# A change to a kernel

A Trainium2 kernel in raw Bass. Each change is traced through the code before it is run; then its result is given, and at the end why.

## The inputs

The reference program's inputs, by name, type and shape:

~~~text
x: float32 [1024, 768]
src: int32 [16384]
dst: int32 [16384]
L0_gnn_W1: float32 [768, 6144]
L0_gnn_a_src1: float32 [8, 768]
L0_gnn_a_dst1: float32 [8, 768]
L0_gnn_b1: float32 [6144]
L0_gnn_W2: float32 [6144, 768]
L0_gnn_a_src2: float32 [1, 768]
L0_gnn_a_dst2: float32 [1, 768]
L0_gnn_b2: float32 [768]
L1_gnn_W: float32 [768, 768]
L1_gnn_b: float32 [768]
~~~

## The kernel

This version passes the check below. Parts that the changes do not touch are left out, as marked.

~~~python
from contextlib import ExitStack
import concourse.bass as bass
from concourse import mybir
P = 128
F32 = mybir.dt.float32
F32R = mybir.dt.float32r
F16 = mybir.dt.float16
BF16 = mybir.dt.bfloat16
I32 = mybir.dt.int32
U8 = mybir.dt.uint8
U16 = mybir.dt.uint16
ALU = mybir.AluOpType
ACT = mybir.ActivationFunctionType
SLOPE = 0.2
EPS_DEN = 1e-16
EPS_LN = 1e-5
FAR = -1e38
XS = 1024.0
DIGIT = 4096
START = 16
def f32(ap):
    return ap.bitcast(F32)
# ... lines 23 to 27 left out
def network(nc, env):
# ... lines 29 to 32 left out
    N, D = x.shape
    E = src.shape[0]
    H = a_s1.shape[0]
    NT, KT = N // P, D // P
    HALF = N // 2
    DT = HALF // P
    CH = E // P
    CG = DIGIT // P
    NG = CH // CG
    RING = 8
    S = START
    assert CH == CG * NG and 2 * KT * H == CG * (NG - 1) and NT == 8 and KT == 6 and CG == 32
    with ExitStack() as ctx:
        def sb(name, shape, dt):
            return ctx.enter_context(nc.sbuf_tensor(name, shape, dt))
        sem = Sems(nc, ctx)
        ps = ctx.enter_context(nc.psum_tensor("ps", [P, 8, 512], F32))
# ... lines 50 to 55 stand in the diff
        work = sb("work", [P, 6, HALF], F32)
        a2 = sb("a2_rows", [P, 2, D], F32)
        xh = sb("xh", [P, NT, D], F16)
        xl = sb("xl", [P, NT, D], F16)
# ... lines 60 to 65 left out
        ones16 = sb("ones16", [P, P], F16)
# ... lines 67 to 70 left out
        b1u = sb("b1u", [P, 2, 8], F32)
        ta = sb("ta", [P, 2, HALF], F32)
        tb = sb("tb", [P, 2, HALF], F32)
# ... lines 74 to 76 left out
        rden = sb("rden", [P, HALF], F32)
        psum_high = sb("p_sums_high", [P, HALF], F32R)
        psum_low = sb("p_sums_low", [P, HALF], F32R)
        zt, ut, et = (work[:, 2 * i:2 * i + 2, :] for i in range(3))
        with ExitStack() as counting:
# ... lines 82 to 87 left out
            src_hot = early("src_hot", [P, RING, N], F16)
            iota = early("iota", [P, N], F16)
            wv = early("wv", [P, KT, D], F32)
            arow = early("arow", [P, 2, 2, D], F32)
            dst_hot = early("dst_hot", [P, RING, HALF], F16)
        ph, pl = [], []
        for i in range(2):
# ... lines 95 to 110 stand in the diff
        with ExitStack() as early_tail:
            def over(name, shape, dt):
                return early_tail.enter_context(nc.sbuf_tensor(name, shape, dt))
            over("pad_e0", [P, FIRST_TENANT + 54592], U8)
            hraw = over("h2_first_half", [P, DT, D], F32)
            over("pad_e1", [P, 12288], U8)
            mask2 = [over(f"mask2_{n}", [P, NT, HALF], BF16) for n in ("second", "first")][::-1]
        with ExitStack() as tail:
            def over(name, shape, dt):
                return tail.enter_context(nc.sbuf_tensor(name, shape, dt))
            over("pad_t0", [P, FIRST_TENANT], U8)
            h2h = [over("h2_high0", [P, DT, D + 2], F32R)]
            h2l = [over("h2_low0", [P, DT, D + 2], F32R)]
            over("pad_t1", [P, 3328], U8)
# ... lines 125 to 146 left out
        with ExitStack() as last_tail:
# ... lines 148 to 159 left out
            over("pad_g3", [P, 6208], U8)
            wgr = over("wg_raw", [P, 2, D], F32)
        clo = ct[:].bitcast(F16)
        def flat(ap):
            letters = "abcd"[:len(ap.shape) - 1]
            return ap.rearrange(f"p {' '.join(letters)} -> p ({' '.join(letters)})") if len(letters) > 1 else ap
        near = digits[:].bitcast(BF16)
        square = as_row[:].bitcast(BF16).rearrange("p (r n) -> p r n", n=HALF)
        lrow = flat(psums[:])[0:2 * H, :]
        edge_f = flat(ta[:])[:, 0:7 * CH].rearrange("p (c e) -> p c e", e=CH)
        edge_i = rden[:].bitcast(I32)[:, 0:2 * CH].rearrange("p (c e) -> p c e", e=CH)
        dst_low = rden[:].bitcast(I32)[:, 2 * CH:3 * CH]
        stat = flat(tb[:])[:, 0:9 * NT].rearrange("p (c t) -> p c t", t=NT)
# ... lines 173 to 178 stand in the diff
            return xT_front[:, k, :] if k < 4 else xT_back[:, k - 4, :]
        s_edges = sem("edges_loaded")
        s_x = sem("x_loaded")
        s_b1 = sem("b1_loaded")
        s_w = [sem(f"w_tile_loaded{k}") for k in range(KT)]
        s_a = [sem(f"a_rows_loaded{i}") for i in range(2)]
        s_const = sem("constants_made")
# ... lines 186 to 193 left out
        s_low = sem("low_digits")
# ... lines 195 to 212 left out
        s_addhi = sem("second_half_counts_added")
        s_near2 = sem("second_half_near_made")
# ... lines 215 to 220 stand in the diff
        m_rows = sem("logit_rows_stored")
        m_mask = sem("mask_half_loaded")
        m_a2 = sem("a2_rows_loaded")
# ... lines 224 to 247 left out
        m_zl = sem("z_low_done")
        m_w1 = [sem(f"w1_loaded{i}") for i in range(2)]
        m_w2 = [sem(f"w2_loaded{i}") for i in range(2)]
        m_w1h, m_w1l = sem("w1_high_done"), sem("w1_low_done")
        m_w2h, m_w2l = sem("w2_high_done"), sem("w2_low_done")
# ... lines 253 to 257 left out
        m_hh = sem("h_high_done")
        m_hl = sem("h_low_done")
        m_o = sem("h2_added")
        m_keep = sem("h2_half_copied")
# ... lines 262 to 275 left out
        t_raw = sem("h2_second_half_kept")
# ... lines 277 to 318 left out
        W2v = W2.rearrange("(c p) d -> p c d", p=P)
# ... lines 320 to 325 left out
        def counter(eng, u0):
            cache = {}
            def at(j, per, n):
                if isinstance(u0, int):
                    return (u0 + j) * per + n + S
                if per not in cache:
                    cache[per] = eng.snap(u0 * per)
                return cache[per] + (j * per + n + S)
            return at
# ... lines 335 to 414 left out
        def sync_tail(sp):
            sp.wait_ge(m_a2, 32)
# ... lines 417 to 445 left out
        def sp_pair(sp, u0):
            at = counter(sp, u0)
            for j in range(2):
                u = reg(sp, u0 + j)
                w1_at, w2_at, p_at, sum_at, last, max_at, spread_at = plan(u)
                if isinstance(u, int) and u == 0:
                    sp.wait_ge(m_top, DT + S)
                    sp.dma_start(as_row[:], logit_rows[1:2, :].to_broadcast([P, N])).then_inc(m_as, 16)
# ... lines 454 to 467 left out
                for t in range(last + 1):
# ... lines 469 to 475 left out
                        spread_sources(sp)
# ... lines 477 to 482 stand in the diff
            sp.dma_start(edge_i[:, 1, :], dst.rearrange("(p c) -> p c", p=P)).then_inc(s_edges, 16)
            for h in range(H):
                if h >= 2:
                    sp.wait_ge(s_v, 2 * KT * (h - 1))
                for sd, a in enumerate((a_s1, a_d1)):
                    sp.dma_start(arow[:, h % 2, sd, :], a[h:h + 1, :].to_broadcast([P, D])).then_inc(s_a[h % 2], 16)
# ... lines 489 to 494 stand in the diff
                sp.sem_inc(s, S)
            for s in m_abr:
                sp.sem_inc(s, 16 + S)
# ... lines 498 to 512 stand in the diff
            for half in range(2):
# ... lines 514 to 517 left out
                if half == 0:
                    sp.wait_ge(m_keep, 6 + S)
                    sp.sem_inc(m_sp, 1)
                    sp.dma_start(h2_dram, work[:]).then_inc(m_store, 16)
# ... lines 522 to 524 left out
        def _(pool):
            pool.memset(half_col, 0.5 - 0.75 / DIGIT).then_inc(s_const, 1)
            pool.iota(iota[:], pattern=[[1, N]], base=0, channel_multiplier=0,
                      allow_small_or_imprecise_dtypes=True).then_inc(s_const, 1)
            pool.memset(ident[:], 0.0).then_inc(s_const, 1)
            pool.wait_ge(s_const, 3)
            pool.affine_select(out=ident[:], in_=ident[:], compare_op=ALU.not_equal, fill=1.0, base=0,
# ... lines 532 to 537 stand in the diff
            dve.wait_ge(s_high, NT * g + b + 1)
            if g == 0:
# ... lines 540 to 544 left out
            dve.scalar_tensor_tensor(out=out, in0=high, scalar=float(DIGIT), in1=ps[:, b, :], op0=ALU.mult,
                                     op1=ALU.add).then_inc(s_low, 1)
        def add_counts(dve, g, b, part):
            dve.wait_ge(s_low, NT * g + b + 1)
            if g >= 2:
                dve.wait_ge(s_add, NT * (g - 2) + b + 1)
            return dve.tensor_tensor(ct[:, b, part], ct[:, b, part], digits[:, b, part], ALU.add)
        def add_second_half(dve, b):
            dve.wait_ge(s_high, NT * (NG - 1) + b + 1)
            add_counts(dve, NG - 1, b, slice(HALF, N)).then_inc(s_addhi, 1)
        def averages(dve, n):
            if n == 0:
                dve.wait_ge(s_xsum, NT)
                dve.tensor_scalar(stat[:, 1, :], stat[:, 0, :], -1.0 / D, None, ALU.mult).then_inc(s_stat, 1)
# ... lines 559 to 577 left out
        def w_sum(dve, q):
# ... lines 579 to 582 left out
            if sd == 0:
                dve.wait_ge(s_w[k], 16 * (h + 1))
            if q >= 2:
                dve.wait_ge(s_v, q - 1)
            dve.tensor_tensor_reduce(v_junk[:, q % 2, :], wv[:, k, :], arow[:, h % 2, sd, :], 1.0, 0.0, ALU.mult,
                                     ALU.add, V[:, k, sd * H + h:sd * H + h + 1]).then_inc(s_v, 1)
        def count_edges(dve):
# ... lines 590 to 593 left out
            dve.tensor_scalar(edge_i[:, 0, :], edge_i[:, 1, :], HALF.bit_length() - 1, None,
                              ALU.logical_shift_right).then_inc(s_prep, 1)
            dve.wait_ge(s_prep, 3)
            dve.tensor_copy(edge_f[:, 1, :], dst_low).then_inc(s_prep, 1)
            dve.tensor_scalar(edge_f[:, 2, :], edge_i[:, 0, :], -float(DIGIT + 1), 1.0, ALU.mult,
                              ALU.add).then_inc(s_prep, 1)
            dve.wait_ge(s_const, 2)
            dve.wait_ge(s_prep, 5)
            def one_hots(c):
                slots_free(dve, c)
                if by_act(c):
                    dve.tensor_scalar(src_hot[:, c % RING, :], iota[:], edge_f[:, 0, c:c + 1], edge_f[:, 6, c:c + 1],
                                      ALU.is_equal, ALU.mult).then_inc(s_src, 1)
                else:
                    dve.tensor_scalar(src_hot[:, c % RING, :], iota[:], edge_f[:, 0, c:c + 1], None,
                                      ALU.is_equal).then_inc(s_src, 1)
                    dve.tensor_scalar(dst_hot[:, c % RING, :], iota[:, 0:HALF], edge_f[:, 1, c:c + 1],
                                      edge_f[:, 2, c:c + 1], ALU.is_equal, ALU.mult).then_inc(s_dst_v, 1)
# ... lines 612 to 659 left out
        def maxima_ab(dve, v, par):
# ... lines 661 to 670 left out
            dve.scalar_tensor_tensor(out=ab[par][:, 1, :], in0=ad, scalar=SLOPE, in1=top[:, 2, :],
                                     op0=ALU.mult, op1=ALU.subtract).then_inc(m_ab, 1)
# ... lines 673 to 683 left out
        def exponent_terms(dve, at, j, s, par, hv, first=False):
# ... lines 685 to 709 left out
        def exponent(dve, at, j, s, first=False, negated=False):
# ... lines 711 to 713 left out
        def weights(dve, at, j, s, tv, first=False):
            dve.wait_ge(m_exp, at(j, NT, s + 1))
            dve.tensor_tensor(slot(tb, s, first), slot(ta, s, first), ct[:, s, bass.ds(tv, HALF)],
                              ALU.mult).then_inc(m_p, 1)
        def weights_summed(dve, at, j, s, par):
# ... lines 719 to 727 left out
            dve.tensor_tensor(psums[:, par, :], before, tb[:, s % 2, :], ALU.add).then_inc(m_sum, 1)
        def weights_low(dve, at, j, s, par, first=False):
            dve.wait_ge(m_ph, at(j, NT, s + 1))
            dve.tensor_tensor(pl[par][:, s, :], slot(tb, s, first), ph[par][:, s, :], ALU.subtract)\
                .then_inc(m_pl, 1)
        def sum_low(dve, at, j, par):
            dve.wait_ge(m_sumhigh, at(j, 1, 1))
            dve.wait_ge(m_den, at(j, 1, 0))
            dve.tensor_tensor(psum_low[:], psums[:, par, :], f32(psum_high[:]), ALU.subtract)\
                .then_inc(m_sumlow, 1)
        def z_scaled(dve, at, j, k, source):
            dve.wait_ge(m_z, at(j, KT, k + 1))
            if k < 2:
                dve.wait_ge(m_zl, at(j, KT, 0))
                dve.wait_ge(m_rden, at(j, 1, 1))
            else:
                dve.wait_ge(m_zl, at(j, KT, k - 1))
# ... lines 745 to 759 stand in the diff
            dve.tensor_scalar(et[:, i % 2, :], ut[:, i % 2, :], 0.0, None, ALU.min).then_inc(m_neg, 1)
        def h_elu(dve, at, j, i):
            dve.wait_ge(m_eexp, at(j, KT, i + 1))
            dve.scalar_tensor_tensor(out=et[:, i % 2, :], in0=et[:, i % 2, :], scalar=-1.0, in1=ut[:, i % 2, :],
# ... lines 764 to 770 stand in the diff
            dve.wait_ge(m_as, 16 + S)
            for t in range(DT):
# ... lines 773 to 780 stand in the diff
                    exponent(dve, at, 0, s, first=True)
                if 1 <= s <= NT:
# ... lines 783 to 786 left out
                if s in (3, 5, 7, 9):
                    if s == 3:
                        dve.wait_ge(m_as, 32 + S)
                        dve.wait_ge(m_mkept, DT)
# ... lines 791 to 796 stand in the diff
                u = reg(dve, u0 + j)
                first = isinstance(u, int) and u == 0
# ... lines 799 to 803 left out
                for t in range(last + 1):
# ... lines 805 to 808 left out
                    if first and t == KT:
                        z_scaled(dve, at, j, 0, ps[:, 0, :])
                        exponent(dve, at, 1, 0, negated=True)
                        for n in range(KT):
                            if n + 1 < KT:
                                z_scaled(dve, at, j, n + 1, ps[:, n + 1, :])
                            z_low(dve, at, j, n)
                            if n == 0:
                                weights(dve, at, 1, 0, tv)
# ... lines 818 to 824 stand in the diff
                        dve.wait_ge(m_u, at(j, KT, -KT))
                        dve.tensor_copy(b1u[:, j, 0:KT], b1c[:, bass.ds(reg(dve, reg(dve, (u0 + j) % H) * KT), KT)])\
                            .then_inc(m_b1, 1)
                    if 0 <= k < KT and not first:
                        if k == 0:
                            dve.wait_ge(m_store, reg(dve, u // H) * 16 + S)
                        z_scaled(dve, at, j, k, bank[(k + 1) % 2])
                    if 0 <= i < KT:
                        h_negative(dve, at, j, i)
                    if t in w1_at and s is None:
                        w1_low(dve, at, j, w1_at[t])
# ... lines 836 to 868 left out
        def reduction(dve, kind, t):
# ... lines 870 to 872 left out
            if kind in ("as", "ad"):
                sd = ("as", "ad").index(kind)
                values = (hraw[:].rearrange("p t d -> p (t d)") if t < DT else flat(work[:]))
                dve.tensor_tensor_reduce(junk2[:, q % 2, :], values[:, t % DT * D:(t % DT + 1) * D], a2[:, sd, :], 1.0,
                                         0.0, ALU.mult, ALU.add, lc2[:, sd, t:t + 1]).then_inc(t_red, 1)
            else:
                n = ("first", "second").index(kind)
                row = ps[:, 5, :] if n == 1 and t < DT else asx[:]
                dve.tensor_tensor_reduce(junk2[:, q % 2, 0:HALF], mask2[n][:, t, :], row, 1.0, FAR,
                                         ALU.add, ALU.max, small2[:, n, t:t + 1]).then_inc(t_red, 1)
        def source_columns(dve, hf):
            c = slice(hf * DT, (hf + 1) * DT)
            dve.wait_ge(t_red, reduced("as", hf * DT + DT - 1))
            dve.tensor_scalar(lc2[:, 2, c], lc2[:, 0, c], -SLOPE, None, ALU.mult).then_inc(t_col, 1)
            dve.tensor_scalar(lc2[:, 3, c], lc2[:, 0, c], -1.0, None, ALU.mult).then_inc(t_col, 1)
        def score_maxima(dve, hf):
# ... lines 889 to 892 left out
            dve.tensor_tensor(small2[:, 3, c], small2[:, 2, c], lc2[:, 1, c], ALU.add).then_inc(t_small, 1)
            dve.wait_ge(t_small, 5 * hf + 2)
            dve.scalar_tensor_tensor(out=small2[:, 2, c], in0=small2[:, 3, c], scalar=SLOPE, in1=small2[:, 3, c],
                                     op0=ALU.mult, op1=ALU.max).then_inc(t_small, 1)
            dve.wait_ge(t_small, 5 * hf + 3)
            dve.scalar_tensor_tensor(out=ab2[hf][:, 1, :], in0=lc2[:, 1, c], scalar=SLOPE, in1=small2[:, 2, c],
                                     op0=ALU.mult, op1=ALU.subtract).then_inc(t_small, 1)
# ... lines 900 to 958 left out
        def x1_made(dve, t):
# ... lines 960 to 967 left out
            part = xt2[:, t, :].rearrange("p (b c) -> p b c", b=2)
# ... lines 969 to 1007 left out
        def vector_tail(dve):
# ... lines 1009 to 1060 left out
            dve.tensor_scalar(dinv[:, 0, :], root[:, 5, NT:2 * NT], XS, None, ALU.mult).then_inc(t_rs, 1)
            dve.tensor_scalar(dinv[:, 1, :], root[:, 5, NT:2 * NT], 1.0 / XS, None, ALU.mult).then_inc(t_rs, 1)
# ... lines 1063 to 1089 left out
            for t in range(NT):
                dve.tensor_tensor(xt2[:, t, :], xt2[:, t, :], b2row[:], ALU.add).then_inc(g_xb, 1)
            for k in range(KT):
                dve.wait_ge(g_wh, k + 1)
                dve.tensor_tensor(wgl[:, k, :], wgr[:, k % 2, :], f32(wgh[:, k, :]), ALU.subtract).then_inc(g_wl, 1)
            for n in range(2 * KT):
                hf, k = divmod(n, KT)
                dve.wait_ge(g_zh, n + 1)
                dve.tensor_tensor(z3l[:, k, hf * HALF:(hf + 1) * HALF], ps[:, k if hf == 0 else 6 + k % 2, :],
                                  f32(z3h[:, k, hf * HALF:(hf + 1) * HALF]), ALU.subtract).then_inc(g_zl, 1)
            for t in range(NT - 1):
                dve.wait_ge(g_o, t + 1)
                dve.wait_ge(g_xb, t + 1)
                part = xt2[:, t, :].rearrange("p (b c) -> p b c", b=2)
                dve.scalar_tensor_tensor(out=part, in0=ps[:, 2 * (t % 3):2 * (t % 3) + 2, 0:384],
                                         scalar=dinv[:, 1, t:t + 1], in1=part, op0=ALU.mult,
                                         op1=ALU.add).then_inc(g_y, 1)
            t = NT - 1
            for c in range(2):
                dve.wait_ge(g_o, t + c + 1)
                dve.wait_ge(g_xb, NT)
                part = xt2[:, t, c * 384:(c + 1) * 384]
                dve.scalar_tensor_tensor(out=part, in0=ps[:, 2 * (t % 3) + c, 0:384], scalar=dinv[:, 1, t:t + 1],
                                         in1=part, op0=ALU.mult, op1=ALU.add).then_inc(g_y, 1)
        @block.vector
        def _(dve):
            for s in (m_top, m_small, m_ab, m_terms, m_expo, m_p, m_pl, m_deneps, m_rden, m_zt, m_zl, m_w1l,
                      m_w2l, m_neg, m_elu, m_hl, m_keep, m_b1):
# ... lines 1118 to 1122 left out
            for half in range(2):
# ... lines 1124 to 1126 left out
                    dve_pair(dve, u0)
                if half == 0:
# ... lines 1129 to 1135 stand in the diff
            act.wait_ge(s_bank, NT * g + b + 1)
            if g >= 2:
                act.wait_ge(s_add, NT * (g - 2) + b + 1)
            out = ct[:, b, HALF:N] if g == 0 else digits[:, b, HALF:N]
            act.activation(out, ps[:, b, :], ACT.Relu, scale=-1.0 / DIGIT, bias=half_col).then_inc(s_high, 1)
        def square_of(act, n, c):
            if n >= 2:
                act.wait_ge(s_dst_a, n - 1)
            act.activation(square[:, n % 2, :], iota[:, 0:HALF], ACT.Square, bias=edge_f[:, 3, c:c + 1])\
                .then_inc(s_sq, 1)
        def target_hot(act, n, c):
            act.wait_ge(s_sq, n + 1)
# ... lines 1148 to 1154 stand in the diff
            for i, c in enumerate(chunks):
# ... lines 1156 to 1173 stand in the diff
                    act.activation(xt[:, n, :], xt[:, n, :], ACT.Identity, bias=stat[:, 1, n:n + 1]).then_inc(s_xc, 1)
                if n >= 1:
                    act.wait_ge(s_xc, n)
                    act.activation(xh[:, n - 1, :].bitcast(BF16), xt[:, n - 1, :], ACT.Square,
# ... lines 1178 to 1185 stand in the diff
                    act.activation(xt[:, n, :], xt[:, n, :], ACT.Relu, scale=stat[:, 8, n:n + 1]).then_inc(s_xr, 1)
# ... lines 1187 to 1210 stand in the diff
            act.activation(lc02[:].rearrange("p t c -> p (t c)"), columns, ACT.Copy, scale=SLOPE).then_inc(s_lc, 1)
            act.activation(b1c[:], ps[:, 6, P:P + H * KT], ACT.Copy).then_inc(s_lc, 1)
            act.wait_ge(s_lc, 3)
            for n, scale in enumerate((-1.0, -SLOPE)):
                act.activation(lcn[:, n, :], lc[:, :, 1:2].rearrange("p t o -> p (t o)"), ACT.Copy, scale=scale)\
                    .then_inc(s_lc, 1)
            act.activation(rden[:, HALF - 1:HALF], ident[:, 0:1], ACT.Exp)
        def second_terms(act, s):
            at = counter(act, 1)
            if s >= 2:
                act.wait_ge(m_p, at(0, NT, s - 1))
            act.activation(ta[:, s % 2, :], ab_rows[1][:, 0, :], ACT.Relu, scale=-1.0, bias=lcn[:, 0, s:s + 1])
# ... lines 1223 to 1227 left out
        def exponential(act, at, j, s, first=False, negated=False):
# ... lines 1229 to 1231 left out
        def weights_high(act, at, j, s, par, first=False):
# ... lines 1233 to 1235 left out
            act.activation(ph[par][:, s, :], slot(tb, s, first), ACT.Copy).then_inc(m_ph, 1)
        def sum_high(act, at, j, par):
            act.wait_ge(m_sum, at(j, NT - 1, NT - 1))
            act.wait_ge(m_den, at(j, 1, 0))
            act.activation(psum_high[:], psums[:, par, :], ACT.Copy).then_inc(m_sumhigh, 1)
        def z_high(act, at, j, k):
            act.wait_ge(m_zt, at(j, KT, k + 1))
            if k == 0:
                act.wait_ge(m_h, at(j, KT, 0))
            act.activation(zh[:, k, :], zt[:, k % 2, :], ACT.Copy).then_inc(m_zh, 1)
# ... lines 1246 to 1262 stand in the diff
            act.activation(et[:, i % 2, :], et[:, i % 2, :], ACT.Exp).then_inc(m_eexp, 1)
        def h_high(act, at, j, i, first):
            act.wait_ge(m_elu, at(j, KT, i + 1))
# ... lines 1266 to 1272 stand in the diff
                act.wait_ge(m_top, t + 1 + S)
                act.activation(mask[:, t, :], ps[:, t, :].bitcast(BF16), ACT.Copy).then_inc(m_mkept, 1)
            act.wait_ge(m_terms, 1 + S)
            for a in range(2):
                act.activation(ab_rows[0][:, a, :], bank[1 - a], ACT.Copy).then_inc(m_fkept, 1)
            for s in range(NT + 2):
                if s < NT:
                    exponential(act, at, 0, s, first=True)
                if 1 <= s <= NT:
                    weights_high(act, at, 0, s - 1, 0, first=True)
# ... lines 1283 to 1288 stand in the diff
            def keep_second_mask(t):
                act.wait_ge(s_mp2, t + 1)
                act.activation(mask1[:, t, :], bank[1].bitcast(BF16), ACT.Copy, scale=-FAR, bias=FAR)\
# ... lines 1292 to 1297 left out
            z_high(act, at, 0, 0)
            keep_second_mask(1)
            exponential(act, at, 1, 0, negated=True)
            z_high(act, at, 0, 1)
# ... lines 1302 to 1339 left out
        def h2_high(act, t):
            hf, r = divmod(t, DT)
            values = flat(hraw[:]) if hf == 0 else flat(work[:])
            act.activation(h2h[hf][:, r, 0:D], values[:, r * D:(r + 1) * D], ACT.Copy).then_inc(t_hh, 1)
        def h2_extra(act, hf):
            one = ones16[:, 0:2].unsqueeze(1).to_broadcast([P, DT, 2])
            act.activation(h2h[hf][:, :, D:D + 2], one, ACT.Copy).then_inc(t_fix, 1)
            act.activation(h2l[hf][:, :, D:D + 2], one, ACT.Copy, scale=0.0).then_inc(t_fix, 1)
# ... lines 1348 to 1362 left out
        def negated_terms(act, n):
            hf, s = divmod(n, NT)
            if n == 0:
                act.wait_ge(t_abp, 1)
                act.wait_ge(t_col, 4)
                act.activation(tb2[:, 0, :], ps[:, 6, :], ACT.Relu, scale=-1.0, bias=lc2[:, 2, 0:1])                    .then_inc(t_tb, 1)
# ... lines 1369 to 1376 left out
            act.activation(tb2[:, n % 2, :], abr[hf][:, 1, :], ACT.Relu, scale=-1.0, bias=lc2[:, 2, s:s + 1])                .then_inc(t_tb, 1)
            act.activation(ta2[:, n % 2, :], abr[hf][:, 0, :], ACT.Relu, scale=-1.0, bias=lc2[:, 3, s:s + 1])                .then_inc(t_tb, 1)
        def counts_high(act, s):
# ... lines 1380 to 1384 left out
            act.activation(chi[s // DT][:, s % DT, :], ct[:, s, :], ACT.Copy).then_inc(t_ch, 1)
# ... lines 1386 to 1390 left out
        def scalar_tail(act):
            for b in range(6):
                act.wait_ge(t_bank, b + 1)
# ... lines 1394 to 1400 stand in the diff
            h2_extra(act, 1)
            act.wait_ge(t_row, 1)
            act.wait_ge(t_red, reduced("second", DT - 1))
            act.activation(asx[:], ps[:, 5, :], ACT.Copy).then_inc(t_rowk, 1)
            negated_terms(act, 0)
            act.activation(abr[0][:, 1, :], ps[:, 6, :], ACT.Copy).then_inc(t_abk, 1)
            for n in range(2 * NT):
                hf, s = divmod(n, NT)
                act.wait_ge(t_expo, n + 1)
                act.activation(ta2[:, n % 2, :], ta2[:, n % 2, :], ACT.Exp, scale=1.0 if n == 0 else -1.0)                    .then_inc(t_exp, 1)
                if n == 0:
                    act.activation(abr[0][:, 0, :], ps[:, 7, :], ACT.Copy).then_inc(t_abk, 1)
# ... lines 1413 to 1415 left out
                act.activation(p2h[hf][:, s, :], tb2[:, n % 2, :], ACT.Copy).then_inc(t_ph, 1)
# ... lines 1417 to 1433 left out
            for k in range(KT):
                act.wait_ge(g_w[k % 2], 16 * (k // 2 + 1))
                act.activation(wgh[:, k, :], wgr[:, k % 2, :], ACT.Copy).then_inc(g_wh, 1)
# ... lines 1437 to 1442 left out
        def _(act):
            act.wait_ge(s_edges, 32)
            act.dma_start(xt[:], x.rearrange("(t p) d -> p t d", p=P)).then_inc(s_x, 16)
            for s in (m_exp, m_ph, m_zh, m_w1h, m_w2h, m_u, m_eexp, m_hh):
# ... lines 1447 to 1450 left out
            for half in range(2):
# ... lines 1452 to 1455 left out
                if half == 0:
# ... lines 1457 to 1463 stand in the diff
            pe.wait_ge(s_src, c + 1)
# ... lines 1465 to 1467 left out
        def turn_x(pe, units):
            for i in units:
                k, nh = i // 2, i % 2
                pe.wait_ge(s_low, NT * (1 + i // 6) + i % 6 + 1)
# ... lines 1472 to 1474 left out
        def logits(pe):
            pe.wait_ge(s_v, 2 * KT * H)
            pe.wait_ge(s_low, NT * 3)
# ... lines 1478 to 1484 left out
        def count_products(pe, g):
            last = 4 if g < NG - 1 else RING
            steps = [(0, 1), *((j,) for j in range(2, CG - last)), tuple(range(CG - last, CG))]
            for step in steps:
                for b in range(NT):
                    if step[0] == 0 and g >= 1:
                        pe.wait_ge(s_low, NT * (g - 1) + b + 1)
# ... lines 1492 to 1505 left out
        def to_row(pe, out, columns):
            for t in range(DT):
                mm = pe.matmul(out[:, t * P:(t + 1) * P], columns[:, t:t + 1].to_broadcast([P, P]), ident[:],
# ... lines 1509 to 1517 left out
        def keep_warm_first(pe, products):
            pe.wait_ge(s_low, NT * NG)
            for n in range(products):
                pe.matmul(ps[:, 5, :], xh[:, 0, 0:P], xh[:, n % NT, 0:512], start=True, stop=True)
# ... lines 1522 to 1527 stand in the diff
                             ident[0:2 * H, 0:2 * H])
            pe.wait_ge(s_b1, 16)
            pe.transpose(ps[:, 6, P:P + H * KT], b1r, ident[0:H * KT, 0:H * KT]).then_inc(s_lcp, 1)
# ... lines 1531 to 1533 left out
            to_row(pe, bank[1], ab[0][:, 0, :])
            pe.wait_ge(s_lc, 3)
            to_row(pe, bank[0], ab[0][:, 1, :])
            keep_warm_first(pe, 14)
        def first_z(pe):
            def part(s, k, terms, start, stop):
# ... lines 1540 to 1595 left out
        def h_tile(pe, at, j, i, first=False):
            pe.wait_ge(m_w1l, at(j, KT, i + 1))
# ... lines 1598 to 1613 left out
        def h2_tile(pe, at, j, i, opens=False):
# ... lines 1615 to 1791 left out
            convolution(pe)
        @block.tensor
# ... lines 1794 to 1800 stand in the diff
                    turn_x(pe, range(0, 6))
# ... lines 1802 to 1806 left out
            for half in range(2):
# ... lines 1808 to 1810 left out
                if half == 0:
                    h2_tile(pe, counter(pe, H - 1), 0, KT - 1)
            pe_pair(pe, END, 1)
            tensor_tail(pe)
def build(nc, x, src, dst, W1, a_s1, a_d1, b1, W2, a_s2, a_d2, b2, Wg, bg, out):
    N, D = x.shape
    H = a_s1.shape[0]
    NT, KT, HALF = N // P, D // P, N // 2
    env = dict(x=x, src=src, dst=dst, W1=W1, a_s1=a_s1, a_d1=a_d1, b1=b1, W2=W2, a_s2=a_s2, a_d2=a_d2,
               b2=b2, Wg=Wg, bg=bg, out=out)
    for name, shape, dt in (("logit_rows", (H, N), F32), ("mask_dram", (2, P, NT // 2, N), BF16),
                            ("ab_dram", (2, 2, HALF), F32), ("as_dram", (HALF,), F32), ("h2_dram", (P, 6, 512), F32)):
        env[name] = nc.dram_tensor(name, shape, dt).ap()
# ... lines 1824 to 1841 left out
~~~

## The check

Each version is built for the chip and then run in the instruction-level simulator with its race detector on. The run must end, and the outputs must be finite and agree with the reference within bounds. A version can fail by a data race, a semaphore race, a deadlock, NaN or inf, wrong values, a read of memory that it has not written, or a refusal by the build. The simulator fills memory that was never written with NaN and refuses most reads of bytes that still belong to an earlier tile.

## Change 1, to the kernel above

~~~diff
--- before.py
+++ after.py
@@ -50,6 +50,7 @@
         h2ps = ps[:, 0:6, :]
         bank = [ps[:, 6, :], ps[:, 7, :]]
         ct = sb("ct", [P, NT, N], U16)
+        scale = sb("scales", [P, 8], F32)
         heads = ExitStack()
         def sb(name, shape, dt):
             return heads.enter_context(nc.sbuf_tensor(name, shape, dt))
@@ -95,16 +96,24 @@
             ph.append(sb(f"p_high{i}", [P, NT, HALF], F16))
             pl.append(sb(f"p_low{i}", [P, NT, HALF], F16))
         mask = sb("mask_half", [P, DT, N], BF16)
-        zh = sb("z_high", [P, KT, HALF], F32R)
-        zl = sb("z_low", [P, KT, HALF], F32R)
+        zh = sb("z_high", [P, KT, HALF], F16)
+        sb("pad_z_high", [P, 2 * KT * HALF], U8)
+        zl = sb("z_low", [P, KT, HALF], F16)
+        sb("pad_z_low", [P, 2 * KT * HALF], U8)
         w1r = sb("w1_raw", [P, 2, KT, P], F32)
-        w1h = sb("w1_high", [P, 2, KT, P], F32R)
-        w1l = sb("w1_low", [P, 2, KT, P], F32R)
+        w1h = sb("w1_high", [P, 2, KT, P], F16)
+        sb("pad_w1_high", [P, 2 * 2 * D], U8)
+        w1l = sb("w1_low", [P, 2, KT, P], F16)
+        sb("pad_w1_low", [P, 2 * 2 * D], U8)
         w2r = sb("w2_raw", [P, 2, D], F32)
-        w2h = sb("w2_high", [P, 2, D], F32R)
-        w2l = sb("w2_low", [P, 2, D], F32R)
-        hh = sb("h_high", [P, 3, HALF], F32R)
-        hl = sb("h_low", [P, 3, HALF], F32R)
+        w2h = sb("w2_high", [P, 2, D], F16)
+        sb("pad_w2_high", [P, 2 * 2 * D], U8)
+        w2l = sb("w2_low", [P, 2, D], F16)
+        sb("pad_w2_low", [P, 2 * 2 * D], U8)
+        hh = sb("h_high", [P, 3, HALF], F16)
+        sb("pad_h_high", [P, 2 * 3 * HALF], U8)
+        hl = sb("h_low", [P, 3, HALF], F16)
+        sb("pad_h_low", [P, 2 * 3 * HALF], U8)
         ab_rows = [sb(f"ab_rows{i}", [P, 2, HALF], F32) for i in range(2)]
         heads.close()
         FIRST_TENANT = 4 * (6 * HALF + 2 * D)
@@ -173,6 +182,15 @@
         b1r = flat(tb[:])[0:H * KT, 128:128 + P]
         ones_raw = flat(tb[:])[:, 384:384 + P]
         half_col = flat(tb[:])[:, 512:513]
+        square_sums = flat(tb[:])[:, 528:528 + 4 * KT * 2].rearrange("p (w n) -> p w n", w=2)
+        norms = flat(tb[:])[:, 600:602]
+        exponent_bits = [flat(tb[:]).bitcast(I32)[:, 604 + 2 * n:606 + 2 * n] for n in range(4)]
+        square_junk = flat(a2[:]).bitcast(BF16)
+        W1_SCALE, W2_SCALE, H_SCALE, H_BACK, H2_BACK = (scale[:, n:n + 1] for n in range(5))
+        def w2_stage(r):
+            if r < 2:
+                return work[:].rearrange("p b c -> p (b c)")[:, 2 * r * D:2 * (r + 1) * D].rearrange("p (c d) -> p c d", d=D)
+            return wv[:, 2 * r - 2:2 * r, :]
         v_junk = junk[:, 0:2, 0:D]
         mask1 = flat(arow[:]).bitcast(BF16)[:, 0:DT * N].rearrange("p (t n) -> p t n", n=N)
         def xT(k):
@@ -215,6 +233,9 @@
         s_mp2 = sem("second_half_mask_turned")
         s_mk2 = sem("second_half_mask_kept")
         s_mst = sem("masks_stored")
+        s_fsq = sem("weight_squares_summed")
+        s_total = sem("square_totals_ready")
+        s_scale = sem("scale_steps")
         m_first = sem("first_rows_ready")
         m_fkept = sem("first_rows_kept")
         m_mkept = sem("first_mask_kept")
@@ -477,6 +498,10 @@
                     if last_head(u) and t == last:
                         sp.wait_ge(m_z, (END + 2) * KT + S)
                         load_masks(sp, 1)
+        def stage_w2(sp, n):
+            if n >= 4:
+                sp.wait_ge(s_fsq, 2 * H + 1 + n - 3)
+            sp.dma_start(w2_stage(n % 4), W2v[:, 2 * n:2 * n + 2, :]).then_inc(s_w[n % 4], 16)
         @block.sync
         def _(sp):
             sp.dma_start(edge_i[:, 0, :], src.rearrange("(p c) -> p c", p=P)).then_inc(s_edges, 16)
@@ -489,6 +514,7 @@
                 for k in range(KT):
                     if h >= 1:
                         sp.wait_ge(s_v, 2 * KT * (h - 1) + 2 * (k + 1))
+                        sp.wait_ge(s_fsq, 2 * (h - 1) + k // 3 + 1)
                     sp.dma_start(wv[:, k, :], W1n[:, k, h, :]).then_inc(s_w[k], 16)
             sp.dma_start(b1r, env["b1"].rearrange("(c p) -> c p", p=P)).then_inc(s_b1, 16)
             for s in (*m_w1, *m_w2, m_store, m_as):
@@ -498,15 +524,23 @@
             for s in (m_mask, m_abs):
                 sp.sem_inc(s, 32 + S)
             sp.wait_ge(s_v, 2 * KT * H)
+            sp.wait_ge(s_fsq, 2 * H)
+            for n in range(4):
+                stage_w2(sp, n)
             for i in range(2):
                 sp.dma_start(w2r[:, i, :], W2v[:, i, :]).then_inc(m_w2[i], 16)
-            sp.dma_start(a2[:, 0, :], env["a_s2"].to_broadcast([P, D])).then_inc(m_a2, 16)
-            sp.dma_start(a2[:, 1, :], env["a_d2"].to_broadcast([P, D])).then_inc(m_a2, 16)
+            for n in range(4, 8):
+                stage_w2(sp, n)
             sp.wait_ge(s_lr, 2)
             sp.dma_start(logit_rows, lrow[0:H, :]).then_inc(m_rows, 16)
             sp.wait_ge(m_rows, 16)
             sp.wait_ge(s_dst_a, made_by(CH - 1, True))
             sp.dma_start(as_row[:], logit_rows[0:1, :].to_broadcast([P, N])).then_inc(m_as, 16)
+            for n in range(8, 4 * KT):
+                stage_w2(sp, n)
+            sp.wait_ge(s_fsq, 2 * H + 1 + 4 * KT)
+            sp.dma_start(a2[:, 0, :], env["a_s2"].to_broadcast([P, D])).then_inc(m_a2, 16)
+            sp.dma_start(a2[:, 1, :], env["a_d2"].to_broadcast([P, D])).then_inc(m_a2, 16)
             sp.wait_ge(s_bank, NT * NG)
             for i in range(2):
                 sp.dma_start(w1r[:, i, :, :], W1v[:, :, i, :]).then_inc(m_w1[i], 16)
@@ -532,6 +566,7 @@
                                pattern=[[-1, P]], channel_multiplier=1).then_inc(s_const, 1)
             pool.wait_ge(s_const, 4)
             pool.tensor_copy(ident_b[:], ident[:]).then_inc(s_const, 1)
+            pool.memset(square_sums, 0.0).then_inc(s_const, 1)
             pool.memset(ones_raw, 1.0).then_inc(s_const, 1)
             pool.memset(ones16[:], 1.0).then_inc(s_const, 1)
         def low_digit(dve, g, b):
@@ -745,15 +780,15 @@
             dve.tensor_tensor(zt[:, k % 2, :], source, rden[:], ALU.mult).then_inc(m_zt, 1)
         def z_low(dve, at, j, k):
             dve.wait_ge(m_zh, at(j, KT, k + 1))
-            dve.tensor_tensor(zl[:, k, :], zt[:, k % 2, :], f32(zh[:, k, :]), ALU.subtract).then_inc(m_zl, 1)
+            dve.tensor_tensor(zl[:, k, :], zt[:, k % 2, :], zh[:, k, :], ALU.subtract).then_inc(m_zl, 1)
         def w1_low(dve, at, j, i):
             dve.wait_ge(m_w1h, at(j, KT, i + 1))
-            dve.tensor_tensor(w1l[:, i % 2, :, :], w1r[:, i % 2, :, :], f32(w1h[:, i % 2, :, :]),
-                              ALU.subtract).then_inc(m_w1l, 1)
+            dve.scalar_tensor_tensor(out=w1l[:, i % 2, :, :], in0=w1r[:, i % 2, :, :], scalar=W1_SCALE,
+                                     in1=w1h[:, i % 2, :, :], op0=ALU.mult, op1=ALU.subtract).then_inc(m_w1l, 1)
         def w2_low(dve, at, j, i):
             dve.wait_ge(m_w2h, at(j, KT, i + 1))
-            dve.tensor_tensor(w2l[:, i % 2, :], w2r[:, i % 2, :], f32(w2h[:, i % 2, :]),
-                              ALU.subtract).then_inc(m_w2l, 1)
+            dve.scalar_tensor_tensor(out=w2l[:, i % 2, :], in0=w2r[:, i % 2, :], scalar=W2_SCALE,
+                                     in1=w2h[:, i % 2, :], op0=ALU.mult, op1=ALU.subtract).then_inc(m_w2l, 1)
         def h_negative(dve, at, j, i):
             dve.wait_ge(m_u, at(j, KT, i + 1))
             dve.wait_ge(m_hl, at(j, KT, i - 1))
@@ -764,7 +799,27 @@
                                      op0=ALU.add, op1=ALU.max).then_inc(m_elu, 1)
         def h_low(dve, at, j, i):
             dve.wait_ge(m_hh, at(j, KT, i + 1))
-            dve.tensor_tensor(hl[:, i % 3, :], et[:, i % 2, :], f32(hh[:, i % 3, :]), ALU.subtract).then_inc(m_hl, 1)
+            dve.scalar_tensor_tensor(out=hl[:, i % 3, :], in0=et[:, i % 2, :], scalar=H_SCALE, in1=hh[:, i % 3, :],
+                                     op0=ALU.mult, op1=ALU.subtract).then_inc(m_hl, 1)
+        def power_scales(dve):
+            one = float(1 << 23)
+            bits, e, back, both = exponent_bits
+            dve.wait_ge(s_total, 1)
+            dve.tensor_reduce(norms, ps[:, 4, 0:8 * KT].rearrange("p (w n) -> p w n", w=2), mybir.AxisListType.X,
+                              ALU.add).then_inc(s_scale, 1)
+            dve.wait_ge(s_scale, 1)
+            dve.tensor_scalar(bits, norms.bitcast(I32), 23, None, ALU.logical_shift_right).then_inc(s_scale, 1)
+            dve.wait_ge(s_scale, 2)
+            dve.tensor_scalar(back, bits, 1.0, 48.0, ALU.add, ALU.max).then_inc(s_scale, 1)
+            dve.wait_ge(s_scale, 3)
+            dve.tensor_scalar(e, back, 1, None, ALU.logical_shift_right).then_inc(s_scale, 1)
+            dve.wait_ge(s_scale, 4)
+            dve.tensor_scalar(scale[:, 0:2].bitcast(I32), e, -one, 204 * one, ALU.mult, ALU.add)
+            dve.tensor_scalar(H_SCALE.bitcast(I32), e[:, 0:1], -one, 200 * one, ALU.mult, ALU.add)
+            dve.tensor_scalar(H_BACK.bitcast(I32), e[:, 0:1], one, 40 * one, ALU.mult, ALU.add)
+            dve.tensor_tensor(both[:, 0:1], e[:, 0:1], e[:, 1:2], ALU.add).then_inc(s_scale, 1)
+            dve.wait_ge(s_scale, 5)
+            dve.tensor_scalar(H2_BACK.bitcast(I32), both[:, 0:1], one, -23 * one, ALU.mult, ALU.add).then_inc(s_scale, 1)
         def first_weights(dve):
             at = counter(dve, 0)
             dve.wait_ge(s_mp, 1)
@@ -773,8 +828,7 @@
                 maximum(dve, 0, t, ps[:, t, :].bitcast(BF16), as_row[:])
             dve.wait_ge(s_lc, 3)
             maxima_ab(dve, 0, 0)
-            for i in range(2):
-                w1_low(dve, at, 0, i)
+            power_scales(dve)
             for s in range(NT + 2):
                 if s < NT:
                     exponent_terms(dve, at, 0, s, 0, 0, first=True)
@@ -791,6 +845,9 @@
                         dve.wait_ge(m_ab, 1 + S)
                     maximum(dve, 1, (s - 3) // 2, mask[:, (s - 3) // 2, :], as_row[:])
             maxima_ab(dve, 1, 1)
+            dve.wait_ge(s_scale, 6)
+            for i in range(2):
+                w1_low(dve, at, 0, i)
         def dve_pair(dve, u0):
             at = counter(dve, u0)
             for j in range(2):
@@ -818,7 +875,7 @@
                     if t == 0:
                         dve.wait_ge(m_den, at(j, 1, 1))
                         dve.wait_ge(m_zt, at(j, KT, 0))
-                        dve.tensor_scalar(rden[:], bank[0], EPS_DEN, XS, ALU.add, ALU.mult)\
+                        dve.tensor_scalar(rden[:], bank[0], EPS_DEN, None, ALU.add)\
                             .then_inc(m_deneps, 1)
                         dve.wait_ge(m_deneps, at(j, 1, 1))
                         dve.reciprocal(rden[:], rden[:]).then_inc(m_rden, 1)
@@ -1129,7 +1186,7 @@
                     dve.wait_ge(m_o, H * KT + S)
                     dve.wait_ge(m_hl, H * KT + S)
                     for b in range(3, 6):
-                        dve.tensor_copy(work[:, b, :], h2ps[:, b, :]).then_inc(m_keep, 1)
+                        dve.tensor_scalar(work[:, b, :], h2ps[:, b, :], H2_BACK, None, ALU.mult).then_inc(m_keep, 1)
             dve_pair(dve, END)
             vector_tail(dve)
         def high_digit(act, g, b):
@@ -1148,7 +1205,25 @@
             slots_free(act, c)
             act.activation(dst_hot[:, c % RING, :], square[:, n % 2, :], ACT.Relu, scale=edge_f[:, 5, c:c + 1],
                            bias=edge_f[:, 4, c:c + 1]).then_inc(s_dst_a, 1)
-        def scalar_hots(act, g):
+        def squares_w1(act, n):
+            h, part = divmod(n, 2)
+            for k in range(3 * part, 3 * part + 3):
+                act.wait_ge(s_w[k], 16 * (h + 1))
+            if n >= 1:
+                act.wait_ge(s_fsq, n)
+            act.activation(square_junk[:, 0:3 * D], wv[:, 3 * part:3 * part + 3, :].rearrange("p k d -> p (k d)"),
+                           ACT.Square, accum_out=square_sums[:, 0, n:n + 1]).then_inc(s_fsq, 1)
+        def squares_b1(act):
+            act.wait_ge(s_b1, 16)
+            act.wait_ge(s_fsq, 2 * H)
+            act.activation(square_junk[0:H * KT, 0:P], b1r, ACT.Square, scale=D ** -0.5,
+                           accum_out=square_sums[0:H * KT, 0, 2 * H:2 * H + 1]).then_inc(s_fsq, 1)
+        def squares_w2(act, n):
+            act.wait_ge(s_w[n % 4], 16 * (H + n // 4 + 1))
+            act.wait_ge(s_fsq, 2 * H + 1 + n)
+            act.activation(square_junk[:, 0:2 * D], w2_stage(n % 4).rearrange("p c d -> p (c d)"), ACT.Square,
+                           accum_out=square_sums[:, 1, n:n + 1]).then_inc(s_fsq, 1)
+        def scalar_hots(act, g, squares):
             chunks = [c for c in range(g * CG, (g + 1) * CG) if by_act(c)]
             n0 = made_by(g * CG - 1, True)
             square_of(act, n0, chunks[0])
@@ -1156,18 +1231,23 @@
                 if i + 1 < len(chunks):
                     square_of(act, n0 + i + 1, chunks[i + 1])
                 target_hot(act, n0 + i, c)
+                if i in squares:
+                    squares_w1(act, squares[i])
         def keep_turned_x(act, units):
             for i in units:
                 k, nh = i // 2, i % 2
                 act.wait_ge(s_xTp, i + 1)
                 act.activation(xT(k)[:, nh * 512:(nh + 1) * 512], ps[:, i % 6, :], ACT.Copy).then_inc(s_xT, 1)
         def count_scalar(act):
-            act.wait_ge(s_const, 7)
+            act.wait_ge(s_const, 8)
             act.activation(ones[:], ones_raw, ACT.Copy).then_inc(s_const, 1)
+            squares_w1(act, 0)
+            squares_w1(act, 1)
             act.wait_ge(s_x, 16)
             for t in range(NT):
                 act.activation(xh[:, t, :].bitcast(BF16), xt[:, t, :], ACT.Copy, accum_out=stat[:, 0, t:t + 1])\
                     .then_inc(s_xsum, 1)
+            squares_w1(act, 2)
             act.wait_ge(s_stat, 1)
             for n in range(NT + 1):
                 if n < NT:
@@ -1178,8 +1258,11 @@
                                    accum_out=stat[:, 2, n - 1:n]).then_inc(s_xsq, 1)
             act.wait_ge(s_stat, 2)
             act.activation(stat[:, 4, :], stat[:, 3, :], ACT.Sqrt).then_inc(s_root, 1)
+            squares_w1(act, 3)
+            squares_w1(act, 4)
             for b in range(NT):
                 high_digit(act, 0, b)
+            squares_w1(act, 5)
             act.wait_ge(s_stat, 7)
             for n in range(NT + 1):
                 if n < NT:
@@ -1187,24 +1270,29 @@
                 if n >= 1:
                     act.wait_ge(s_xr, n)
                     act.activation(xh[:, n - 1, :], xt[:, n - 1, :], ACT.Copy).then_inc(s_xhi, 1)
+                if n in (4, NT):
+                    squares_w1(act, 6 + n // NT)
             act.wait_ge(s_prep, 9)
-            scalar_hots(act, 1)
+            scalar_hots(act, 1, {4: 8, 10: 9, 16: 10})
             for b in range(NT):
                 high_digit(act, 1, b)
+            squares_w1(act, 11)
             keep_turned_x(act, range(0, 6))
-            scalar_hots(act, 2)
+            scalar_hots(act, 2, {3: 12, 8: 13, 14: 14, 20: 15})
+            squares_b1(act)
             for b in range(NT):
                 high_digit(act, 2, b)
+            for n in range(4):
+                squares_w2(act, n)
             keep_turned_x(act, range(6, 12))
             for nh in range(2):
                 act.wait_ge(s_lrp, nh + 1)
                 act.activation(lrow[:, nh * 512:(nh + 1) * 512], ps[0:2 * H, 6 + nh, :], ACT.Copy, scale=1.0 / XS)\
                     .then_inc(s_lr, 1)
+            for n in range(4, 4 * KT):
+                squares_w2(act, n)
             for b in range(NT):
                 high_digit(act, 3, b)
-            at = counter(act, 0)
-            for i in range(2):
-                w1_high(act, at, 0, i)
             act.wait_ge(s_lcp, 1)
             columns = ps[:, 6, 0:NT * 2 * H]
             act.activation(lc[:].rearrange("p t c -> p (t c)"), columns, ACT.Copy).then_inc(s_lc, 1)
@@ -1246,17 +1334,18 @@
         def w1_high(act, at, j, i):
             act.wait_ge(m_w1[i % 2], at(j, 8 * KT, 16 * (i // 2 + 1)))
             act.wait_ge(m_h, at(j, KT, i - 1))
-            act.activation(w1h[:, i % 2, :, :], w1r[:, i % 2, :, :], ACT.Copy).then_inc(m_w1h, 1)
+            act.activation(w1h[:, i % 2, :, :], w1r[:, i % 2, :, :], ACT.Identity, scale=W1_SCALE).then_inc(m_w1h, 1)
         def w2_high(act, at, j, i):
             act.wait_ge(m_w2[i % 2], at(j, 8 * KT, 16 * (i // 2 + 1)))
             act.wait_ge(m_o, at(j, KT, i - 1))
-            act.activation(w2h[:, i % 2, :], w2r[:, i % 2, :], ACT.Copy).then_inc(m_w2h, 1)
+            act.activation(w2h[:, i % 2, :], w2r[:, i % 2, :], ACT.Identity, scale=W2_SCALE).then_inc(m_w2h, 1)
         def h_biased(act, at, j, i):
             act.wait_ge(m_h, at(j, KT, i + 1))
             if i == 0:
                 act.wait_ge(m_b1, at(j, 1, 1))
             act.wait_ge(m_elu, at(j, KT, i - 1))
-            act.activation(ut[:, i % 2, :], bank[(i + 1) % 2], ACT.Identity, bias=b1u[:, j, i:i + 1])\
+            act.activation(ut[:, i % 2, :], bank[(i + 1) % 2], ACT.Identity, scale=H_BACK,
+                           bias=b1u[:, j, i:i + 1])\
                 .then_inc(m_u, 1)
         def h_exp(act, at, j, i):
             act.wait_ge(m_neg, at(j, KT, i + 1))
@@ -1266,7 +1355,7 @@
             if first and i == 0:
                 act.wait_ge(s_mst, 32)
             act.wait_ge(m_o, at(j, KT, i - 2))
-            act.activation(hh[:, i % 3, :], et[:, i % 2, :], ACT.Copy).then_inc(m_hh, 1)
+            act.activation(hh[:, i % 3, :], et[:, i % 2, :], ACT.Identity, scale=H_SCALE).then_inc(m_hh, 1)
         def first_scalar(act):
             at = counter(act, 0)
             for t in range(DT):
@@ -1283,6 +1372,9 @@
                 if s >= 2:
                     act.wait_ge(s_addhi, s - 1)
                     act.activation(near[:, s - 2, HALF:N], ct[:, s - 2, HALF:N], ACT.Sign).then_inc(s_near2, 1)
+            act.wait_ge(s_scale, 6)
+            for i in range(2):
+                w1_high(act, at, 0, i)
             for a in range(2):
                 act.wait_ge(m_first, a + 3)
                 act.activation(ab_rows[1][:, a, :], bank[1], ACT.Copy).then_inc(m_fkept, 1)
@@ -1394,7 +1486,7 @@
                 if b == 0:
                     act.wait_ge(m_zl, (END + 2) * KT + S)
                     act.wait_ge(m_hl, (END + 2) * KT + S)
-                act.activation(work[:, b, :], h2ps[:, b, :], ACT.Copy).then_inc(t_raw, 1)
+                act.activation(work[:, b, :], h2ps[:, b, :], ACT.Identity, scale=H2_BACK).then_inc(t_raw, 1)
             act.wait_ge(t_raw, 6)
             for t in range(DT, NT):
                 h2_high(act, t)
@@ -1457,7 +1549,7 @@
                     act.wait_ge(m_o, H * KT + S)
                     act.wait_ge(m_hl, H * KT + S)
                     for b in range(3):
-                        act.activation(work[:, b, :], h2ps[:, b, :], ACT.Copy).then_inc(m_keep, 1)
+                        act.activation(work[:, b, :], h2ps[:, b, :], ACT.Identity, scale=H2_BACK).then_inc(m_keep, 1)
             act_pair(act, END)
             scalar_tail(act)
         def hots_ready(pe, c):
@@ -1522,6 +1614,11 @@
         def first_rows(pe):
             for s in range(NT):
                 turn_near(pe, s)
+                if s == DT - 1:
+                    pe.wait_ge(s_low, NT * (NG - 1) + 5)
+                    pe.wait_ge(s_fsq, 2 * H + 1 + 4 * KT)
+                    pe.matmul(ps[:, 4, 0:8 * KT], ones_raw, square_sums.rearrange("p w n -> p (w n)"), start=True,
+                              stop=True).then_inc(s_total, 1)
             pe.wait_ge(s_low, NT * (NG - 1) + 7)
             for t in range(NT):
                 pe.transpose(ps[:, 6, t * 2 * H:(t + 1) * 2 * H], lrow[:, t * P:(t + 1) * P],
@@ -1794,7 +1891,7 @@
         def _(pe):
             for s in (m_den, m_z, m_h, m_o):
                 pe.sem_inc(s, S)
-            pe.wait_ge(s_const, 8)
+            pe.wait_ge(s_const, 9)
             for g in range(NG):
                 if g == 2:
                     pe.wait_ge(s_xr, NT)
~~~

### Trace

1. The diff, in order.
 - `scale` [P,8] F32 is new, 32 B per partition, placed before `heads`.
 - z, w1, w2 and h high/low become F16, each with a U8 pad.
 - New views lie in `tb` (`square_sums`, `norms`, `exponent_bits`), in `a2` (`square_junk`), and in `work`/`wv` (`w2_stage`).
 - New semaphores are `s_fsq`, `s_total` and `s_scale`.
 - SP gains `stage_w2` loads on `s_w[0..3]` and an `s_fsq` wait on W1 reloads. The `a2` loads move later.
 - Pool adds one memset, so the `s_const` waits become 8 and 9.
 - DVE gets scaled low parts, `power_scales`, a later `w1_low`, and `rden` without XS.
 - ACT gets squares, scaled high parts and a later `w1_high`. PE gets one matmul into bank 4.

2. Sizes. The assert gives 12H = 32(NG-1), and four groups appear (`high_digit(act, 3, b)`), so H = 8. `zh` is 6*512*2 = 6144 plus pad 2*6*512 = 6144, which equals the old 12288. `w1h` and `w2h` are 3072 + 3072 = 6144. `hh` is 3*512*2 = 3072 plus 3072. Offsets after each tensor stay, and everything moves by 32 B. The space total cannot be formed; growth is 32 B.

3. `s_const`. Pool increments are half_col 1, iota 2, ident 3, affine 4, ident_b 5, square_sums 6, ones_raw 7, ones16 8. ACT's `ones` makes 9. ACT waits 8 and PE waits 9, both full counts, so the zeros are in place before any accumulator output.

4. Views in `tb` (1024 words). stat is 0:72, b1r 128:256, ones_raw 384:512, half_col 512, square_sums 528:576, norms 600:602, and exponent bits 604:612. They are disjoint. W1 uses columns 0..15, b1 column 16, W2 24 columns; columns 17..23 hold the memset zeros.

5. Does W2 staging overwrite live bytes? Stages r=0,1 cover words 0..3071 of `work`, exactly its size. Stages 2 and 3 are `wv[:, 2:4]` and `wv[:, 4:6]`. `w2r` is loaded while they are live. Counting from ph: 32768 + 8192 (mask) + 24576 (z) gives w1r at 65536, w2r at 83968, w2h at 90112, w2l at 96256, hh at 102400. In the counting set, with src_hot at X, iota is X+16384, wv X+18432, arow X+36864. X itself depends on left-out lines. X = 65536 fits the printed waits: hh at 102400 coincides with arow, which explains the `s_mst` wait in `h_high`, and w1r coincides with src_hot, which explains `s_bank`. Then w2r is exactly `wv[:, 0:2]`, the pair that `w2_stage` avoids. The stages before it wait for `s_v` 96 and `s_fsq` 16, so head 7 has been read.

6. Stage reuse. Stage n waits `s_fsq` 17+n-3; the square of n-4 makes 17+(n-4)+1, the same value. First reuse n=4 waits 18, middle n=12 waits 26, last n=23 waits 37. `s_w[n%4]` waits 16*(8+n//4+1), and an earlier DMA on that semaphore has been consumed. `a2` loads wait 41, the last use of `square_junk`.

7. Can the squares deadlock with DVE and SP? Square n needs `s_v` 6n from n=2: 12 at n=3, 24 at n=5, 36 at n=7. W1 reload for head h needs `s_fsq` 2h-1 or 2h. If one `w_sum` goes with each chunk of groups 0..2, n=7 needs chunk 35, whose ring slot held chunk 27 of group 0. n=8, after five ACT hots, needs chunk 41, hence 33 consumed; five hots cover at least chunk 36. n=15, after 21 hots of group 2, needs chunk 83, hence 75 consumed. In the other direction head 2's second half, q=30, needs n=3, which follows `s_stat` 2. The placement of `averages` is in left-out lines, as is `by_act`, which must give at least 17 and 21 chunks. Nothing printed forms a cycle.

8. SP and ACT at the W2 phase. Stages 4..7 wait 18..21, made by `squares_w2` 0..3 before `keep_turned_x`. Stages 8..23 follow `s_lr` 2, `m_rows` and the ACT hots, all before ACT's second square loop. ACT finishes 4..7 from loads already issued. The count 16+1+24 = 41 matches every final wait.

9. Bank 4. The matmul waits `s_low` 29, so group 3's digit of bank 4 has been read. `turn_near` serves the mask copies in banks 0..3, and warming uses bank 5. `ones_raw` and `square_sums` are complete. Does first_z overwrite bank 4 before DVE reduces it? z needs p values that DVE's terms start after `power_scales`; the exact waits are left out, yet that data chain orders them.

10. `power_scales`. Each read-after-write has a wait. Three writes before `both` carry no increment; the Trainium skill's VectorE page does not promise visibility without a semaphore, but their readers wait for `s_scale` 6. The queue is strict FIFO per the TensorE page, and these later updates complete behind them. Sources of step 6 are `both`, guarded by 5.

11. Values. e is half the biased exponent, at least 24. W scale is 2^(77-e), h scale 2^(73-e1), H_BACK 2^(e1-87). z now keeps 1024, so the h product is 2^10*2^(77-e1) = 2^(87-e1): inverse. H2_BACK is 2^(e1+e2-150), inverse of 77+73. Integers times 2^23 below 204*2^23 are exact in fp32 and below 2^31.

12. Range. The norm is at most about 2^(e-64), so scaled weights stay at or below about 2^13. z is at most about 27.7*1024 = 28378. Scaled h is at most about 512*27.7 = 14190 plus the b1 part, which the norm includes with D^-0.5. All lie under the F16 limit, and low parts keep about 22 bits. Both h2 evacuations use H2_BACK in all branches: banks 0..2 ACT, 3..5 DVE, and `t_raw`.

13. Moved `w1_high`/`w1_low`. ACT runs them after the exponent loop and waits only for `s_scale` 6, the loads and `m_h`. DVE's `w1_low` then waits `m_w1h`. Neither is needed by the preceding loops. `tensor_tensor` and `scalar_tensor_tensor` mix F32 with F16, and matmul pairs z/w1 and h/w2 change together.

14. Forecast: no printed fault stands. The riskiest access is W2 staging in `wv` beside the `w2r` load; the waits on `s_v` 96 and `s_fsq` 16 and the stage choice `wv[:, 2 * r - 2:2 * r, :]` close it. The residual risk is a hang through unseen placement of `averages` and `w_sum`.

Verdict before the run: it passes the check (chance of passing: 77 in 100).

### Result

The version passed the check.

## Why change 1 passed

A near version failed with a semaphore race:

~~~text
SemaphoreRace: SP (I-219) increments semaphore 103:w_tile_loaded0 from 128 to 144 and is not ordered after Activation (I-5526)'s wait for it >= 128, which can be met by SP (I-192) (incremented it to 128) and also by this update: on hardware the wait may pass after either.
~~~

From that version to this one:

~~~diff
--- before.py
+++ after.py
@@ -524,9 +524,7 @@
             for s in (m_mask, m_abs):
                 sp.sem_inc(s, 32 + S)
-            for n in range(2):
-                stage_w2(sp, n)
             sp.wait_ge(s_v, 2 * KT * H)
             sp.wait_ge(s_fsq, 2 * H)
-            for n in range(2, 4):
+            for n in range(4):
                 stage_w2(sp, n)
             for i in range(2):
@@ -1283,8 +1281,8 @@
             scalar_hots(act, 2, {3: 12, 8: 13, 14: 14, 20: 15})
             squares_b1(act)
+            for b in range(NT):
+                high_digit(act, 2, b)
             for n in range(4):
                 squares_w2(act, n)
-            for b in range(NT):
-                high_digit(act, 2, b)
             keep_turned_x(act, range(6, 12))
             for nh in range(2):
~~~

The tightest place is the reuse of `s_w[0]` to `s_w[3]`, which counted the W1 loads and now also count `stage_w2`. Eight heads bring each to 128. `squares_w1` for head 7 waits `s_w[k]` at `16 * (h + 1)` = 128, and so does DVE's `w_sum`. The first `stage_w2` on each semaphore raises it to 144, so it must be ordered, for each engine's wait, after that wait or after the increments that the wait counted.

Here all four first stages follow `sp.wait_ge(s_v, 2 * KT * H)` (96, DVE has passed its waits) and `sp.wait_ge(s_fsq, 2 * H)` (16, ACT has passed `squares_w1` 14 and 15).

The near version issued stages 0 and 1 above those two lines. Its message shows the effect: SP takes `w_tile_loaded0` from 128 to 144, unordered after Activation's wait for 128, which the new load could also meet. The wait is likely that of `squares_w1(act, 14)`; the message gives only ids. The rule behind the message: a wait must not be open to an increment that is ordered neither after the wait nor after the increments that the wait counted. The Trainium skill's DMA page agrees that two DMAs in flight on one semaphore can satisfy a wait before the earlier data has fully landed.

Later stages are held by `sp.wait_ge(s_fsq, 2 * H + 1 + n - 3)`, which follows the square that waited on the same semaphore.

On a chip. No chip run of this version is shown, and a pass in the simulator leaves that open.

The trace in hindsight. The forecast was right. Step 5 decided it, with step 6: it found the waits at 96 and 16 before the first stages, but used them for bytes in `wv`, not for the 128-to-144 increment. Step 6 did treat the semaphore for later stages.

Step 7 is false in "square n needs `s_v` 6n": the waits give 6(n-1), as its own 12 at n=3 shows. Step 12 is false in "at most about 2^(e-64)", "2^13" and "512*27.7 = 14190": for an even exponent field the bound is 2^(e-63), giving 2^14 and 1024*27.7, about 28400 before bias, still inside F16.

Steps 7 and 9 rested on left-out lines; the pass settles, for the simulator, the hang and bank 4 doubts.

To carry over. When a semaphore that counted one series of DMA loads is reused for a second series, check that the first new load is issued only after every engine has passed its wait for the old final count, or after the loads that this count covers have completed, even if the new load writes a different buffer.
